# Attention normalisation moved to token-major layout, with a head transpose, a one-step-later output projection and a shifted LayerNorm/router schedule

A Trainium2 kernel in raw Bass, reviewed for correctness before it was run.

## The reference

~~~python
import numpy as np
import jax
import jax.numpy as jnp
def _softmax(x, axis=-1):
    return jax.nn.softmax(x, axis=axis)
def _gelu(x):
    return jax.nn.gelu(x, approximate=True)
def _silu(x):
    return jax.nn.silu(x)
def _sigmoid(x):
    return jax.nn.sigmoid(x)
def _layernorm(x, axis=-1, eps=1e-05):
    m = jnp.mean(x, axis=axis, keepdims=True)
    v = jnp.var(x, axis=axis, keepdims=True)
    return (x - m) / jnp.sqrt(v + eps)
def _scatter_add(tgt, idx, src, axis=0):
    return tgt.at[idx].add(src)
def _segment_sum(src, seg, n):
    return jax.ops.segment_sum(src, seg, n)
kernel_name = 'mk_seq_postln_d1_jaxref_r8_2f11e6'
def setup_inputs(seed: int=0):
    np.random.seed(seed)
    _w = jnp.asarray
    def _L0_attn_setup():
        import jax, jax.numpy as jnp
        import numpy as np
        EMBED = 128
        WIN = 128
        NUM_HEADS = 16
        HQ = 16
        HKV = 4
        HEAD_DIM = EMBED // NUM_HEADS
        G = HQ // HKV
        key = jax.random.key(seed)
        k = jax.random.split(key, 5)
        B, S = (1, 256)
        x = jax.random.normal(k[0], (B, S, EMBED), dtype=jnp.float32)
        Wq = jax.random.normal(k[1], (HQ * HEAD_DIM, EMBED), dtype=jnp.float32) * 0.02
        Wk = jax.random.normal(k[2], (HKV * HEAD_DIM, EMBED), dtype=jnp.float32) * 0.02
        Wv = jax.random.normal(k[3], (HKV * HEAD_DIM, EMBED), dtype=jnp.float32) * 0.02
        Wo = jax.random.normal(k[4], (EMBED, HQ * HEAD_DIM), dtype=jnp.float32) * 0.02
        return {'x': x, 'Wq': Wq, 'Wk': Wk, 'Wv': Wv, 'Wo': Wo}
    _L0_attn_in = _L0_attn_setup()
    def _L0_ffn_setup():
        import jax, jax.numpy as jnp
        import numpy as np
        TOP_K = 2
        key = jax.random.key(seed)
        ks = jax.random.split(key, 5)
        B, T, D, E, F = (2, 256, 128, 8, 256)
        scale_d = 1.0 / np.sqrt(D)
        scale_f = 1.0 / np.sqrt(F)
        return {'x': jax.random.normal(ks[0], (B, T, D), jnp.float32), 'kernel_router_DE': jax.random.normal(ks[1], (D, E), jnp.float32) * scale_d, 'kernel_gating_EDF': jax.random.normal(ks[2], (E, D, F), jnp.float32) * scale_d, 'kernel_up_EDF': jax.random.normal(ks[3], (E, D, F), jnp.float32) * scale_d, 'kernel_down_EFD': jax.random.normal(ks[4], (E, F, D), jnp.float32) * scale_f}
    _L0_ffn_in = _L0_ffn_setup()
    _d = {'L0_attn_x': _L0_attn_in['x'], 'L0_attn_Wq': _L0_attn_in['Wq'], 'L0_attn_Wk': _L0_attn_in['Wk'], 'L0_attn_Wv': _L0_attn_in['Wv'], 'L0_attn_Wo': _L0_attn_in['Wo'], 'L0_ffn_kernel_router_DE': _L0_ffn_in['kernel_router_DE'], 'L0_ffn_kernel_gating_EDF': _L0_ffn_in['kernel_gating_EDF'], 'L0_ffn_kernel_up_EDF': _L0_ffn_in['kernel_up_EDF'], 'L0_ffn_kernel_down_EFD': _L0_ffn_in['kernel_down_EFD']}
    _x0 = _d['L0_attn_x']
    _d['L0_attn_x'] = jax.random.normal(jax.random.fold_in(jax.random.key(seed), 1), (2, 2048, 128), dtype=_x0.dtype)
    del _x0
    return _d
def reference(L0_attn_x, L0_attn_Wq, L0_attn_Wk, L0_attn_Wv, L0_attn_Wo, L0_ffn_kernel_router_DE, L0_ffn_kernel_gating_EDF, L0_ffn_kernel_up_EDF, L0_ffn_kernel_down_EFD):
    def _L0_attn_ref(x, Wq, Wk, Wv, Wo):
        import jax, jax.numpy as jnp
        import numpy as np
        EMBED = 128
        WIN = 128
        NUM_HEADS = 16
        HQ = 16
        HKV = 4
        HEAD_DIM = EMBED // NUM_HEADS
        G = HQ // HKV
        B, S, _ = x.shape
        W = 2 * WIN + 1
        scale = 1.0 / np.sqrt(HEAD_DIM).astype(np.float32)
        Q = (x @ Wq.T).reshape(B, S, HKV, G, HEAD_DIM)
        K = (x @ Wk.T).reshape(B, S, HKV, HEAD_DIM)
        V = (x @ Wv.T).reshape(B, S, HKV, HEAD_DIM)
        offs = jnp.arange(W) - WIN
        idx = jnp.arange(S)[:, None] + offs[None, :]
        valid = (idx >= 0) & (idx < S)
        idxc = jnp.clip(idx, 0, S - 1)
        K_win = K[:, idxc]
        V_win = V[:, idxc]
        scores = jnp.einsum('bskgd,bswkd->bskgw', Q, K_win) * scale
        scores = jnp.where(valid[None, :, None, None, :], scores, jnp.float32(-jnp.inf))
        attn = jax.nn.softmax(scores, axis=-1)
        out = jnp.einsum('bskgw,bswkd->bskgd', attn, V_win)
        out = out.reshape(B, S, HQ * HEAD_DIM)
        return out @ Wo.T
    def _L0_ffn_ref(x, kernel_router_DE, kernel_gating_EDF, kernel_up_EDF, kernel_down_EFD):
        import jax, jax.numpy as jnp
        import numpy as np
        TOP_K = 2
        E = kernel_router_DE.shape[-1]
        x = x.astype(jnp.float32)
        router_logits_BTE = jnp.einsum('BTD,DE->BTE', x, kernel_router_DE)
        probs_BTE = jax.nn.softmax(router_logits_BTE.astype(jnp.float32), axis=-1)
        weights_BTX, indices_BTX = jax.lax.top_k(probs_BTE, TOP_K)
        norm_weights_BTX = jax.nn.softmax(weights_BTX, axis=-1)
        one_hot_BTXE = jax.nn.one_hot(indices_BTX, num_classes=E, dtype=jnp.float32)
        full_weights_BTE = jnp.sum(one_hot_BTXE * norm_weights_BTX[..., None], axis=2)
        gating_BTEF = jnp.einsum('BTD,EDF->BTEF', x, kernel_gating_EDF)
        fuse_BTEF = jax.nn.silu(gating_BTEF) * jnp.einsum('BTD,EDF->BTEF', x, kernel_up_EDF)
        down_BTED = jnp.einsum('BTEF,EFD->BTED', fuse_BTEF, kernel_down_EFD)
        out_BTD = jnp.einsum('BTED,BTE->BTD', down_BTED, full_weights_BTE)
        return out_BTD.astype(jnp.float32)
    x = L0_attn_x
    x = _layernorm(x + _L0_attn_ref(x, L0_attn_Wq, L0_attn_Wk, L0_attn_Wv, L0_attn_Wo), axis=-1)
    x = _layernorm(x + _L0_ffn_ref(x, L0_ffn_kernel_router_DE, L0_ffn_kernel_gating_EDF, L0_ffn_kernel_up_EDF, L0_ffn_kernel_down_EFD), axis=-1)
    return x
_drawn_inputs = setup_inputs
def setup_inputs(seed=0):
    import zlib
    import numpy as np
    out = dict(_drawn_inputs(seed))
    spreads = {}
    factors = {'L0_attn_Wq': 8.0, 'L0_attn_Wk': 8.0, 'L0_attn_Wv': 2.886}
    for name, (base, spread) in spreads.items():
        noise = np.random.default_rng([zlib.crc32(name.encode()), seed]).standard_normal(out[name].shape)
        drawn = base * np.exp(spread * noise) if base else spread * noise
        out[name] = jnp.asarray(drawn.astype(out[name].dtype))
    for name, factor in factors.items():
        out[name] = (out[name] * factor).astype(out[name].dtype)
    return out
~~~

## The kernel before

This version passed the check below.

Parts that the change does not touch are left out, as marked.

~~~python
from contextlib import ExitStack
import numpy as np
import concourse.bass as bass
from concourse import mybir
F32 = mybir.dt.float32
F32R = mybir.dt.float32r
BF16 = mybir.dt.bfloat16
I32 = mybir.dt.int32
ALU = mybir.AluOpType
ACT = mybir.ActivationFunctionType
AX = mybir.AxisListType
P = 128
D = 128
SEQ = 2048
NB = 2
TOK = NB * SEQ
NT = TOK // P
TPS = SEQ // P
KV, G, HD = 4, 4, 8
NR, NV = 2, 2
GT = 4 * P
NGR = TOK // GT
TC = G * P
E, F = 8, 256
FH = F // P
NH = E * FH
SCALE = 1.0 / float(np.sqrt(np.float32(HD)))
BIG = 1e30
EPS = 1e-5
RSQRT_SEED = 0x5F3759DF
KA, KB = 48, 50
RING = 8
RT_OPS = 23
RT_TILES = 8
LN2_OPS = 23
C_ID = 0
C_REV = C_ID + P
C_ADD = C_REV + E
C_DREP = C_ADD + 32
C_SEL = C_DREP + 32
C_VSEL = C_SEL + 2
C_BLK = C_VSEL + 2
C_ROW = C_BLK + 16
C_LO = C_ROW + 2
C_F32_END = C_LO + 2
C_ONEQ = C_F32_END
C_AL = C_ONEQ + P
C_AR = C_AL + 32
C_ONEK = C_AR + 32
C_BL = C_ONEK + P
C_BR = C_BL + 64
C_END = C_BR + 64
M_ONEQ, M_AL, M_AR, M_ONEK, M_BL, M_BR, M_END = (c - C_ONEQ for c in (C_ONEQ, C_AL, C_AR, C_ONEK, C_BL, C_BR, C_END))
FIRST = -2
# ... lines 55 to 62 left out
ITEMS = []
# ... lines 64 to 68 left out
AT = {it: n for n, it in enumerate(ITEMS)}
COUNT = {}
# ... lines 71 to 73 left out
N_A = sum(it[0] == "A" for it in ITEMS)
N_B = len(ITEMS) - N_A
# ... lines 76 to 83 left out
    return [pieces[n:n + 2] for n in range(0, len(pieces), 2)]
ROUND_AT = {}
for t_ in range(NT):
    for n_ in range(len(rounds(t_))):
        ROUND_AT[t_, n_] = len(ROUND_AT) + 1
ITEM_ROUND = {}
for t_ in range(NT):
    for n_, pieces_ in enumerate(rounds(t_)):
        for i_, half_ in pieces_:
            ITEM_ROUND[t_, i_] = max(ITEM_ROUND.get((t_, i_), 0), ROUND_AT[t_, n_])
B_LIST = [it for it in ITEMS if it[0] == "B"]
def ln_group(s):
    m = (s - 5) // 4
    return m if (s - 5) % 4 == 0 and 0 <= m < NGR else None
def x_tile(s):
    t = s - 6
    return t if 0 <= t < NT else None
def lg_group(s):
    m = (s - 10) // 4
    return m if (s - 10) % 4 == 0 and 0 <= m < NGR else None
def rt_batch(s):
    m = (s - 15) // 8
    return m if (s - 15) % 8 in (0, 1) and 0 <= m < NT // RT_TILES else None
def projected(s):
    for n in range(1, NGR):
        for what, at in (("q", max(4 * n - 7, FIRST)), ("k", 4 * n - 5), ("v", 4 * n - 4)):
            if s == at:
                return n, what
    return None
TAIL_END = NT + 9
SMALL, STEP_OF = {}, {}
for s_ in range(FIRST, TAIL_END):
    if 0 <= s_ + 1 < NT:
        SMALL["nm", s_ + 1] = len(SMALL) + 1
    if x_tile(s_) is not None:
        SMALL["x1T", x_tile(s_)] = len(SMALL) + 1
    if projected(s_) is not None:
        SMALL[projected(s_)[::-1]] = len(SMALL) + 1
    if lg_group(s_) is not None:
        SMALL["lg", lg_group(s_)] = len(SMALL) + 1
    for key_ in SMALL:
        STEP_OF.setdefault(key_, s_)
def k_ready(n):
    return 5 * n + 4
def attention_moe(nc, x, xT, wq, wk, wv, wo, wr, wg, wu, wd, consts, out, q_scr):
    with ExitStack() as ctx:
        def sb(name, shape, dt=F32):
            return ctx.enter_context(nc.sbuf_tensor(name, shape, dt))
        def sem(name):
            return ctx.enter_context(nc.semaphore(name))
        cst = sb("cst", [P, C_F32_END])
        mraw = sb("mraw", [P, M_END])
        ident = cst[:, C_ID:C_ID + P]
# ... lines 137 to 148 left out
        ql = sb("ql", [P, GT], F32R)
        ks = sb("ks", [P, GT])
        kh = sb("kh", [P, GT], F32R)
        kt = sb("kt", [P, GT])
        q = sb("q", [P, 2, 4, TC], F32R)
        kx = sb("kx", [P, SEQ // 32, NV, 32], F32R)
        vx = sb("vx", [P, SEQ // 64, NR, 32])
        probs = sb("probs", [P, RING, NR, GT])
        mp = sb("mp", [P, 2, 2, NR, 4, NV])
        nmz = sb("nmz", [P, 2, P], F32R)
        stage = sb("stage", [4 * KV, 2, P], F32R)
        po = sb("po", [P, GT])
        rden = sb("rden", [P, P])
        attT = sb("attT", [P, P])
        st6 = sb("st6", [P, 4, 6])
        mv = sb("mv", [P, 2, 4, 2])
        nw = sb("nw", [P, 2, 3, 4])
        x1T = sb("x1T", [P, TOK])
        lgs = sb("lgs", [P, NT, E])
        rt = sb("rt", [P, 8, RT_TILES, E])
        rs = sb("rs", [P, 11, RT_TILES])
        wt = sb("wt", [P, NT, E])
        xh = sb("xh", [P, 2, GT], F32R)
        xl = sb("xl", [P, 2, GT], F32R)
        raw = sb("raw", [P, 1024])
        gh = sb("gh", [P, E * F], F32R)
# ... lines 175 to 180 left out
        pX = [ctx.enter_context(nc.psum_tensor(f"pX{i}", [P, 2, 512], F32)) for i in range(3)]
        pV = ctx.enter_context(nc.psum_tensor("pV", [P, 512], F32))
        pM = ctx.enter_context(nc.psum_tensor("pM", [P, 512], F32))
# ... lines 184 to 234 left out
        s_out = sem("s_out")
        def wait(eng, s, n):
            if n > 0:
                eng.wait_ge(s, n)
        def pair(item):
            return pX[AT[item] % 3]
        def wait_pair(eng, item):
            n = AT[item] - 3
            if n >= 0:
                old = ITEMS[n]
                eng.wait_ge(a_max if old[0] == "A" else exp_done, COUNT[old])
        def tile(t):
            return z[:, t, :]
        NORMS = 12
        MOE_STEPS = {max(2 * i - 1, 0): NT + i for i in range(TAIL_END - NT)}
        block = ctx.enter_context(nc.Block())
        @block.sync
        def _(sp):
            xg = xT.rearrange("d (n t) -> d n t", t=2 * GT)
            sp.dma_start(xt[:, 0, :], xg[:, 0, :]).then_inc(xt_in, 16)
            sp.dma_start(wq_sb[:], wq).then_inc(s_wq, 16)
            sp.dma_start(wk_sb[:], wk).then_inc(s_wk, 16)
            sp.dma_start(cst[:], consts[:, 0:C_F32_END]).then_inc(s_cst, 16)
            sp.dma_start(wv_sb[:], wv).then_inc(s_wv, 16)
            sp.wait_ge(xt_in, 16)
            sp.dma_start(xt[:, 1, :], xg[:, 1, :]).then_inc(xt_in, 16)
            def queries_out(n):
                scr = q_scr[n % 2]
                wait(sp, q_in, 96 * n)
                for j, src in enumerate((qh, ql)):
                    sp.wait_ge(q_split, 2 * n + j + 1)
# ... lines 266 to 279 left out
            def step(s):
                if 0 <= s + 1 < NT:
                    a = s + 1
                    sp.wait_ge(m_evac, SMALL["nm", a])
                    wait(sp, nm_in, 64 * a)
                    for v in range(KV):
                        row = 64 * (v // 2) + KA + v % 2
# ... lines 287 to 289 left out
                for n in range(1, NGR):
# ... lines 291 to 294 left out
                    if s == 4 * n - 4 and n + 1 < NGR:
                        sp.wait_ge(m_evac, SMALL["v", n])
                        sp.wait_ge(xt_in, 16 * (n + 1))
                        sp.dma_start(xt[:, (n + 1) % 2, :], xg[:, n + 1, :]).then_inc(xt_in, 16)
                if s == FIRST:
                    sp.dma_start(wo_sb[:], wo).then_inc(s_wts, 16)
                    sp.dma_start(wr_sb[:], wr).then_inc(s_wts, 16)
                    sp.dma_start(z[:], x.rearrange("(t p) d -> p t d", p=P)).then_inc(s_z, 16)
                    sp.dma_start(wd_sb[:], wd).then_inc(s_wd, 16)
                if 2 <= s < 10 and s % 2 == 0:
                    c = (s - 2) // 2
                    wait(sp, s_split, 2 * c)
                    sp.dma_start(raw[:], (wg, wu)[c // 2][:, (c % 2) * 1024:(c % 2 + 1) * 1024]).then_inc(s_raw, 16)
            queries_out(0)
# ... lines 309 to 312 left out
            for b in range(NGR):
                sp.wait_ge(ln2_ops, b * LN2_OPS + LN2_OPS)
                sp.dma_start(out.rearrange("(t p) d -> p t d", p=P)[:, b * 4:b * 4 + 4, :],
                             z[:, b * 4:b * 4 + 4, :]).then_inc(s_out, 16)
            sp.wait_ge(s_out, 16 * NGR)
        @block.gpsimd
        def _(pool):
# ... lines 320 to 326 left out
            def spread_values(n):
                if n >= 4:
                    t = min(4 * (n - 4) + 4, TPS - 1)
                    pool.wait_ge(pv_done, ROUND_AT[t, len(rounds(t)) - 1])
                c0 = (8 * n) % (SEQ // 64)
                pool.tensor_tensor(
                    vx[:, c0:c0 + 8, :, 0:16], vs[:].rearrange("p c (a e) -> p c a e", a=NR),
                    cst[:, C_BLK:C_BLK + 16].rearrange("p (c a e) -> p c a e", c=1, a=1).broadcast_to([P, 8, NR, 16]),
                    ALU.mult).then_inc(v_done, 1)
            def project(n, what):
                if what == "k":
                    done = k_ready(n - 1)
                    pool.wait_ge(m_evac, SMALL["k", n])
                    pool.wait_ge(k_ops, done)
                    pool.tensor_copy(kh[:], ks[:]).then_inc(k_ops, 1)
                    pool.wait_ge(k_ops, done + 1)
                    pool.tensor_scalar(kt[:], kh[:].bitcast(F32), cst[:, C_LO:C_LO + 1], None, ALU.mult).then_inc(k_ops, 1)
                    pool.wait_ge(k_ops, done + 2)
                    pool.tensor_tensor(kh[:], ks[:], kt[:], ALU.subtract).then_inc(k_ops, 1)
                    pool.wait_ge(k_ops, done + 3)
                    if n >= 4:
                        pool.wait_ge(b_psum, b_done(min(4 * (n - 4) + 4, TPS - 1)))
                    for v in range(NV):
                        spread_keys(n, v).then_inc(k_ops, 1)
                if what == "q":
                    pool.wait_ge(m_evac, SMALL["q", n])
                    pool.wait_ge(q_out, 128 * n)
                    pool.tensor_copy(qh[:], qs[:]).then_inc(q_split, 1)
                    pool.wait_ge(q_split, 2 * n + 1)
                    pool.tensor_tensor(ql[:], qs[:], qh[:].bitcast(F32), ALU.subtract).then_inc(q_split, 1)
                if what == "v":
                    pool.wait_ge(m_evac, SMALL["v", n])
                    spread_values(n)
            pool.wait_ge(k_ops, 2)
# ... lines 361 to 364 left out
            def norm(m):
                a, y, h = (nw[:, m % 2, i, :] for i in range(3))
                pool.wait_ge(ln_seed, 2 * m + 2)
                for n in range(NORMS):
                    wait(pool, ln_ops, m * NORMS + n)
                    if n % 4 == 0:
                        op = pool.tensor_tensor(h, y, y, ALU.mult)
# ... lines 372 to 379 left out
                for i in range(4):
                    pool.tensor_scalar(tile(4 * m + i), tile(4 * m + i), mv[:, m % 2, i, 0:1], y[:, i:i + 1],
                                       ALU.subtract, ALU.mult).then_inc(x1_done, 1)
            def split_weights(c):
                hi, lo = ((gh, gl), (uh, ul))[c // 2]
                cols = slice((c % 2) * 1024, (c % 2 + 1) * 1024)
                pool.wait_ge(s_raw, 16 * c + 16)
                pool.tensor_copy(hi[:, cols], raw[:]).then_inc(s_split, 1)
                pool.wait_ge(s_split, 2 * c + 1)
                pool.tensor_tensor(lo[:, cols], raw[:], hi[:, cols].bitcast(F32), ALU.subtract).then_inc(s_split, 1)
            def split_tokens(b):
                pool.wait_ge(m_evac, SMALL["x1T", 4 * b + 3])
                if b >= 2:
                    pool.wait_ge(u_psum, (b - 1) * NH)
                cols = x1T[:, b * GT:(b + 1) * GT]
                pool.tensor_copy(xh[:, b % 2, :], cols).then_inc(xh_done, 1)
                pool.wait_ge(xh_done, b + 1)
                pool.tensor_tensor(xl[:, b % 2, :], cols, xh[:, b % 2, :].bitcast(F32),
# ... lines 398 to 412 left out
        def _(pe):
# ... lines 414 to 419 left out
            def scores_a(t, i):
# ... lines 421 to 439 left out
                else:
# ... lines 441 to 445 left out
                    for pr in range(NR):
                        mm = pe.matmul(bank[:, pr, 0:256].rearrange("p (a k) -> p a k", k=32),
                                       mask_rows(pr, M_ONEQ, M_ONEQ + P),
                                       mask_rows(pr, M_AR, M_AR + 32).rearrange("p (o k) -> p o k", o=1).broadcast_to([64, 8, 32]),
                                       start=False, stop=True, skip_group_check=True)
                mm.then_inc(a_psum, 1)
            def scores_b(t, i):
                item = ("B", t, i)
# ... lines 454 to 457 left out
                wait_pair(pe, item)
                def triangle(pr, a, b, cols):
                    return pe.matmul(bank[:, pr, a * P:b * P].rearrange("p (c g t) -> p c g t", g=G, t=32),
                                     mask_rows(pr, M_ONEK, M_ONEK + P),
# ... lines 462 to 475 left out
                else:
# ... lines 477 to 482 left out
                    for pr in range(NR):
                        mm = triangle(pr, 0 if left else 2, 4 if right else 2, M_BL if left else M_BR)
                mm.then_inc(b_psum, 1)
            def values(t, n):
                first = [True, True]
                if n == 0:
                    wait(pe, att_done, t)
                    need = t if last_of_batch(t) else t + 1
                    pe.wait_ge(v_done, need // 4 + 1)
                pieces = rounds(t)[n]
                pe.wait_ge(exp_done, max(COUNT["B", t, i] for i, half in pieces))
                c = 2 * (t % TPS)
                for part, (i, half) in enumerate(pieces):
# ... lines 496 to 499 left out
                    src = probs[:, (COUNT["B", t, i] - 1) % RING]
                    for pr in range(NR):
                        row = 32 * (2 * part + pr)
                        mm = pe.matmul(pV[row:row + 32, cols], vx[:, chunk, pr, :], src[:, pr, cols],
                                       start=n == 0, stop=True, skip_group_check=True)
                mm.then_inc(pv_done, 1)
            def maxima(a):
                pe.wait_ge(nm_done, a + 1)
                return pe.matmul(pM[:, 0:P], nmz[:, a % 2, :], identr[:], start=True, stop=True,
                                 skip_group_check=True)
            def sums(t):
                pe.wait_ge(oT_done, t + 1)
                for at, cols in ((0, C_ADD), (P, C_DREP)):
                    for g in range(G):
                        mm = pe.matmul(pV[32 * g:32 * g + 32, at:at + P], cst[:, cols:cols + 32],
                                       po[:].rearrange("p (c g t) -> p c g t", c=4, g=G)[:, :, g, :], start=at == 0, stop=True, skip_group_check=True)
                mm.then_inc(nd_psum, 1)
            def output(t):
                pe.wait_ge(att_done, t + 1)
                pe.matmul(pM[:, 256:384], attT[:], wo_sb[:], start=True, stop=True,
                          skip_group_check=True).then_inc(y_psum, 1)
            def turn(t):
                pe.wait_ge(x1_done, t + 1)
                return pe.transpose(pM[:, P:2 * P], tile(t), ident)
            def logits(m):
                pe.wait_ge(m_evac, SMALL["x1T", 4 * m + 3])
                for t in range(4 * m, 4 * m + 4):
                    mm = pe.matmul(pM[:, (t % 4) * E:(t % 4 + 1) * E], x1T[:, t * P:(t + 1) * P], wr_sb[:],
                                   start=t % 4 == 0, stop=True, skip_group_check=True)
                mm.then_inc(m_psum, 1)
            def tokens(n):
                return xt[:, n % 2, :].rearrange("p (c o k) -> p c o k", o=2, k=32)[:, :, 0, :]
            def values_of(bank, n):
# ... lines 533 to 536 left out
            def project(n, what):
# ... lines 538 to 542 left out
                else:
                    mm = values_of(pM, n)
                mm.then_inc(m_psum, 1)
            def a_item(t, i):
                if 0 <= t < NT and i in a_items(t):
                    scores_a(t, i)
            def b_item(t, i):
                if 0 <= t < NT and i in b_items(t):
                    scores_b(t, i)
            def has(t):
                return 0 <= t < NT
            def step(s):
                if s == FIRST:
                    pe.wait_ge(s_const, 4)
                if s == 1:
                    pe.wait_ge(s_wts, 32)
                a_item(s + 2, 0)
                b_item(s, 0)
                if has(s - 1):
                    for n in range(1, len(rounds(s - 1))):
                        values(s - 1, n)
                if has(s + 1) or x_tile(s) is not None:
                    wait(pe, z_done, min(s - 1, NT))
                    at = SMALL["nm", s + 1] if has(s + 1) else SMALL["x1T", x_tile(s)]
                    wait(pe, m_evac, at - 1)
                if has(s + 1):
                    mm = maxima(s + 1)
                if x_tile(s) is not None:
                    mm = turn(x_tile(s))
                if has(s + 1) or x_tile(s) is not None:
                    mm.then_inc(m_psum, int(has(s + 1)) + int(x_tile(s) is not None))
                a_item(s + 2, 1)
                b_item(s, 1)
                a_item(s + 2, 2)
                if has(s - 1):
                    sums(s - 1)
                if projected(s) is not None:
                    wait(pe, m_evac, SMALL[projected(s)[::-1]] - 1)
                    project(*projected(s))
                if lg_group(s) is not None:
                    pe.wait_ge(m_evac, SMALL["lg", lg_group(s)] - 1)
                    logits(lg_group(s))
                b_item(s, 2)
                a_item(s + 2, 3)
                b_item(s, 3)
                if has(s - 1):
                    wait(pe, m_evac, max((SMALL[key] for key in SMALL if STEP_OF[key] <= s), default=0))
                    output(s - 1)
                if has(s):
                    values(s, 0)
                a_item(s + 2, 4)
                b_item(s, 4)
            pe.wait_ge(xt_in, 16)
            pe.wait_ge(s_wq, 16)
            pe.matmul(pX[0][:, 0, :], wq_sb[:], tokens(0), start=True, stop=True, skip_group_check=True).then_inc(p0_psum, 1)
            pe.wait_ge(s_wk, 16)
            pe.matmul(pX[0][:, 1, :], wk_sb[:], tokens(0), start=True, stop=True, skip_group_check=True).then_inc(p0_psum, 1)
            pe.wait_ge(s_wv, 16)
            values_of(pX[1][:, 0, :], 0).then_inc(p0_psum, 1)
            pe.wait_ge(k_ops, k_ready(0))
            pe.wait_ge(q_split, 2)
            pe.wait_ge(v0_copied, 1)
            for s in range(FIRST, NT):
# ... lines 606 to 610 left out
            def gate_up(b, n):
                cols = slice(n * P, (n + 1) * P)
                def product(bank, hi, lo):
                    pe.matmul(bank, hi[:, cols], xh[:, b % 2, :], start=True, stop=False)
                    pe.matmul(bank, hi[:, cols], xl[:, b % 2, :], start=False, stop=False)
                    return pe.matmul(bank, lo[:, cols], xh[:, b % 2, :], start=False, stop=True)
                wait(pe, sg_done, b * NH + n - 1)
                wait(pe, h_done, b * NH + n - 1)
                product(pX[0][:, n % 2, :], gh, gl).then_inc(g_psum, 1)
                product(pX[1][:, n % 2, :], uh, ul).then_inc(u_psum, 1)
            def down(b, e):
                bank = pX[2][:, e % 2, :]
                wait(pe, h_done, b * NH + FH * e + FH)
                wait(pe, acc_done, b * E + e - 1)
                for t in range(4):
                    for f in range(FH):
                        n = FH * e + f
                        mm = pe.matmul(bank[:, t * P:(t + 1) * P], hid[:, n % 4, t * P:(t + 1) * P],
                                       wd_sb[:, n, :], start=f == 0, stop=f == FH - 1, skip_group_check=True)
                mm.then_inc(d_psum, 1)
            for b in range(NGR):
                pe.wait_ge(xl_done, b + 1)
# ... lines 633 to 642 left out
        def _(act):
# ... lines 644 to 651 left out
            act.activation(kx[:, 0:16, 0, :], kh[:].bitcast(F32).rearrange("p (c k) -> p c k", k=32), ACT.Identity,
                           bias=cst[:, C_SEL:C_SEL + 1], scale=cst[:, C_ROW:C_ROW + 1]).then_inc(k_ops, 1)
            act.copy(identr[:], ident).then_inc(s_const, 1)
            act.wait_ge(s_zero, 2)
            for v in range(NV):
                act.activation(vx[:, :, :, 16 + v], ident[:, 0:64].rearrange("p (c r) -> p c r", r=NR), ACT.Identity,
                               bias=cst[:, C_VSEL + v:C_VSEL + v + 1], scale=0.0).then_inc(s_const, 1)
            act.wait_ge(s_mask, 16)
            act.copy(mask[:], mraw[:]).then_inc(s_const, 1)
            def project(n, what):
                act.wait_ge(m_psum, SMALL[what, n])
                if what == "k":
                    act.wait_ge(k_ops, k_ready(n - 1))
                    act.activation(ks[:], pM[:], ACT.Copy).then_inc(m_evac, 1)
                elif what == "q":
                    act.wait_ge(q_split, 2 * n)
                    act.activation(qs[:], pM[:], ACT.Copy, scale=SCALE).then_inc(m_evac, 1)
                else:
                    act.wait_ge(v_done, n)
                    act.activation(vs[:].rearrange("p c e -> p (c e)"), pM[:, 0:256], ACT.Copy).then_inc(m_evac, 1)
            def exps(t, i):
                if not (0 <= t < NT and i in b_items(t)):
# ... lines 674 to 680 left out
                dst = probs[:, (n - 1) % RING]
                src = pair(item)
                if i == 4 and (first_of_batch(t) or last_of_batch(t)):
                    cols = slice(256, 512) if first_of_batch(t) else slice(0, 256)
                    act.activation(dst[:, :, cols], src[:, :, cols], ACT.Exp).then_inc(exp_done, 1)
                else:
                    act.activation(dst, src[:], ACT.Exp).then_inc(exp_done, 1)
            def step(s):
                exps(s, 0)
                if 0 <= s - 1 < NT:
                    act.wait_ge(pv_done, ROUND_AT[s - 1, len(rounds(s - 1)) - 1])
                    wait(act, nd_psum, s - 1)
                    act.copy(po[:], pV[:]).then_inc(oT_done, 1)
                if 0 <= s + 1 < NT:
                    a = s + 1
                    act.wait_ge(m_psum, SMALL["x1T", x_tile(s)] if x_tile(s) is not None else SMALL["nm", a])
                    wait(act, nm_in, 64 * (a - 1))
                    act.activation(stage[:, a % 2, :], pM[0:4 * KV, 0:P], ACT.Copy).then_inc(m_evac, 1)
                t = x_tile(s)
                if t is not None:
                    act.wait_ge(m_psum, SMALL["x1T", t])
                    act.copy(x1T[:, t * P:(t + 1) * P], pM[:, P:2 * P]).then_inc(m_evac, 1)
                exps(s, 1)
                if projected(s) is not None:
                    project(*projected(s))
                m = lg_group(s)
                if m is not None:
                    act.wait_ge(m_psum, SMALL["lg", m])
                    act.copy(lgs[:, 4 * m:4 * m + 4, :], pM[:, 0:4 * E].rearrange("p (t e) -> p t e", e=E)).then_inc(m_evac, 1)
                exps(s, 2)
                exps(s, 3)
                if rt_batch(s) is not None:
                    m = rt_batch(s)
                    if (s - 15) % 8 == 0:
                        act.wait_ge(rt_ops, m * RT_OPS + 2)
                        act.activation(rt[:, 1], rt[:, 0], ACT.Exp).then_inc(rt_exp, 1)
                    else:
                        act.wait_ge(rt_ops, m * RT_OPS + 17)
                        act.activation(rs[:, 7, :], rs[:, 6, :], ACT.Exp).then_inc(rt_exp, 1)
                exps(s, 4)
            for s in range(FIRST, NT):
                step(s)
            act.wait_ge(pv_done, ROUND_AT[NT - 1, 0])
            for b in range(NGR):
                for n in range(NH):
                    if b == 0 and n in MOE_STEPS:
                        step(MOE_STEPS[n])
                    if b == 0 and n == 0:
                        act.wait_ge(pv_done, len(ROUND_AT))
                    act.wait_ge(g_psum, b * NH + n + 1)
                    wait(act, h_done, b * NH + n - 1)
                    act.activation(sg[:, n % 2, :], pX[0][:, n % 2, :], ACT.Silu).then_inc(sg_done, 1)
        @block.vector
        def _(dve):
# ... lines 735 to 748 left out
            def each(v):
                return v.rearrange("p (t o) -> p t o", o=1).broadcast_to([P, RT_TILES, E])
            def rt_op(m, n):
                lg = lgs[:, m * RT_TILES:(m + 1) * RT_TILES, :]
                ls, ex, pr, eq, key, one1, one2, p2 = (rt[:, i] for i in range(8))
                mx, sm, ri, m1, km, m2, dm, e2, den, w1, w2 = (rs[:, i, :] for i in range(11))
                rev = cst[:, C_REV:C_REV + E].rearrange("p (o e) -> p o e", o=1).broadcast_to([P, RT_TILES, E])
                if n == 0:
                    dve.wait_ge(m_evac, SMALL["lg", 2 * m + 1])
                if n == 2:
                    dve.wait_ge(rt_exp, m * 2 + 1)
                if n == 17:
                    dve.wait_ge(rt_exp, m * 2 + 2)
                wait(dve, rt_ops, m * RT_OPS + n)
                def largest(dst, src):
                    return dve.tensor_reduce(dst, src, AX.X, ALU.max)
# ... lines 765 to 811 left out
            def largest_score(t, i):
# ... lines 813 to 817 left out
                if i == 0:
                    wait(dve, nm_done, t - 1)
                if i < 4:
                    c = 4 * (t % TPS)
                    n = (min(c + i + 4, SEQ // 32) - max(c + i - 4, 0)) * 32
                    dve.tensor_reduce(mp[:, t % 2, 0, :, i, :],
                                      src[:, :, 0:2 * n].rearrange("p r (c v k) -> p r v c k", v=NV, k=32),
                                      AX.XY, ALU.max).then_inc(a_max, 1)
                else:
                    dve.tensor_reduce(mp[:, t % 2, 1].rearrange("p r c v -> p r (c v)"),
                                      src[:, :, 0:256].rearrange("p r (a k) -> p r a k", k=32),
                                      AX.X, ALU.max).then_inc(a_max, 1)
            def negated(t):
                parts = 1 if last_of_batch(t) else 2
                dve.wait_ge(a_max, COUNT["A", t, a_items(t)[-1]])
                if t >= 2:
                    dve.wait_ge(m_psum, SMALL["nm", t - 2])
                dve.tensor_reduce(nmz[:, t % 2, 0:4 * KV].rearrange("p (r v c) -> p r c v", r=NR, v=NV),
                                  mp[:, t % 2, 0:parts].rearrange("p n r c v -> p r c v n"),
                                  AX.X, ALU.max, negate=True).then_inc(nm_done, 1)
            def step(s):
                t, a = s - 1, s + 2
                m, half = rt_batch(s), (s - 15) % 8
                largest_score(a, 0)
                if 0 <= t - 1 < NT:
                    dve.wait_ge(st_done, t)
                    dve.bn_aggr(mv[:, ((t - 1) // 4) % 2, (t - 1) % 4, :], st6[:, (t - 1) % 4, :]).then_inc(mv_done, 1)
                largest_score(a, 1)
                g = ln_group(s)
                if g is not None:
                    y = nw[:, g % 2, 1, :]
                    dve.wait_ge(mv_done, 4 * g + 4)
                    if g >= 2:
                        dve.wait_ge(x1_done, 4 * (g - 1))
                    dve.tensor_scalar(nw[:, g % 2, 0, :], mv[:, g % 2, :, 1], EPS, None, ALU.add).then_inc(ln_seed, 1)
                    dve.wait_ge(ln_seed, 2 * g + 1)
                    dve.tensor_scalar(y.bitcast(I32), nw[:, g % 2, 0, :].bitcast(I32), -0.5, float(RSQRT_SEED),
                                      ALU.mult, ALU.add).then_inc(ln_seed, 1)
                if m is not None and half == 0:
                    for n in range(0, 2):
                        rt_op(m, n)
                largest_score(a, 2)
                if 0 <= t < NT:
                    dve.wait_ge(nd_psum, t + 1)
                    wait(dve, att_done, t)
                    dve.reciprocal(rden[:], pV[:, P:2 * P]).then_inc(den_done, 1)
                    dve.wait_ge(den_done, t + 1)
                    wait(dve, y_psum, t)
                    dve.tensor_tensor(attT[:], pV[:, 0:P], rden[:], ALU.mult).then_inc(att_done, 1)
                if m is not None and half == 1:
                    for n in range(17, RT_OPS):
                        rt_op(m, n)
                largest_score(a, 3)
                largest_score(a, 4)
                if 0 <= a < NT:
                    negated(a)
                if 0 <= t < NT:
                    if t == 0:
                        dve.wait_ge(s_z, 16)
                    dve.wait_ge(y_psum, t + 1)
                    dve.tensor_tensor(tile(t), pM[:, 256:384], tile(t), ALU.add).then_inc(z_done, 1)
                if m is not None and half == 0:
                    for n in range(2, 9):
                        rt_op(m, n)
                if 0 <= t < NT:
                    if t >= 4:
                        dve.wait_ge(mv_done, t - 3)
                    dve.wait_ge(z_done, t + 1)
                    dve.bn_stats(st6[:, t % 4, :], tile(t)).then_inc(st_done, 1)
                if m is not None and half == 0:
                    for n in range(9, 17):
                        rt_op(m, n)
            dve.wait_ge(q_split, 1)
            dve.scalar_tensor_tensor(ql[:], pX[0][:, 0, :], SCALE, qh[:].bitcast(F32), ALU.mult,
                                     ALU.subtract).then_inc(q_split, 1)
            dve.wait_ge(k_ops, 1)
            dve.wait_ge(s_cst, 16)
            dve.scalar_tensor_tensor(kh[:], kh[:].bitcast(F32), cst[:, C_LO + 1:C_LO + 2], pX[0][:, 1, :], ALU.mult,
                                     ALU.add).then_inc(k_ops, 1)
            for s in range(FIRST, NT):
                step(s)
            def hidden(b, n):
                dve.wait_ge(sg_done, b * NH + n + 1)
                dve.wait_ge(u_psum, b * NH + n + 1)
                wait(dve, d_psum, b * E + (n - 4) // 2 + 1)
                dve.tensor_tensor(hid[:, n % 4, :], sg[:, n % 2, :], pX[1][:, n % 2, :], ALU.mult).then_inc(h_done, 1)
            def accumulate(b, e):
                bank = pX[2][:, e % 2, :]
                dve.wait_ge(d_psum, b * E + e + 1)
                wait(dve, acc_done, b * E + e)
                if e == 0 and b % 2 == 0:
                    dve.wait_ge(rt_ops, (b // 2 + 1) * RT_OPS)
# ... lines 910 to 913 left out
            def ln2_op(b, n):
                if n >= 8:
                    wait(dve, ln2_ops, b * LN2_OPS + n)
                if n < 4:
                    dve.bn_stats(st6[:, n, :], tile(b * 4 + n)).then_inc(ln2_ops, 1)
                elif n < 8:
                    dve.bn_aggr(mv[:, 0, n - 4, :], st6[:, n - 4, :]).then_inc(ln2_ops, 1)
                elif n < 19:
                    rsqrt_op(n - 8, mv[:, 0, :, 1])
                else:
                    i = n - 19
                    dve.tensor_scalar(tile(b * 4 + i), tile(b * 4 + i), mv[:, 0, i, 0:1], nw[:, 0, 1, i:i + 1],
                                      ALU.subtract, ALU.mult).then_inc(ln2_ops, 1)
            for b in range(NGR):
                for n in range(NH):
# ... lines 929 to 947 left out
            for n in range(LN2_OPS):
                if n == 0:
                    dve.wait_ge(acc_done, NGR * E)
                if n == 4:
                    dve.wait_ge(ln2_ops, (NGR - 1) * LN2_OPS + 4)
                ln2_op(NGR - 1, n)
def constants():
    cst = np.zeros((P, C_END), np.float32)
    cst[:, C_ID:C_ID + P] = np.eye(P)
    cst[:, C_REV:C_REV + E] = np.arange(E, 0, -1)
    for part in range(2):
        for pr in range(NR):
            base = 32 * (2 * part + pr)
            for v in range(NV):
                for e in range(HD):
                    cst[base + HD * v + e, C_ADD + (2 * pr + v) * HD + e] = 1.0
                    cst[base + 16 + v, C_DREP + (2 * pr + v) * HD + e] = 1.0
    for pr in range(NR):
        for v in range(NV):
            cst[64 * pr + KA + v, C_SEL + v] = 1.0
    for v in range(NV):
        cst[:, C_VSEL + v] = np.arange(P) // 32 % 2 == v
        cst[:, C_BLK + HD * v:C_BLK + HD * v + HD] = cst[:, C_VSEL + v:C_VSEL + v + 1]
    row = np.arange(P) % 64
    for v in range(NV):
        cst[:, C_ROW + v] = (row < KA) & (row // HD % 2 == v)
    cst[:, C_LO] = (row >= 32) & (row < KA)
    cst[:, C_LO + 1] = -cst[:, C_LO]
    k = np.arange(64)[:, None]
# ... lines 977 to 985 left out
def kernel(L0_attn_x, L0_attn_Wq, L0_attn_Wk, L0_attn_Wv, L0_attn_Wo, L0_ffn_kernel_router_DE,
# ... lines 987 to 1011 left out
    ins = [nc.dram_tensor(n, a.shape, mybir.dt.from_np(a.dtype), kind="ExternalInput").ap() for n, a in arrays.items()]
    out = nc.dram_tensor("out", (TOK, D), F32, kind="ExternalOutput").ap()
    q_scr = nc.dram_tensor("q_scr", (2, 2, NR, 16, GT // 32, G, 32), F32, kind="Internal").ap()
# ... lines 1015 to 1018 left out
~~~

## The change

The per-head sums now use the attention result as the stationary operand. Each token lands on its own partition with 32 numerators and 4 denominators per group, so the reciprocal covers 16 columns instead of 128. The normalised heads are transposed on the PE into the free quarter of `pM`, copied by ScalarE into a double-buffered `attT`, and projected one step later. The residual, LayerNorm, transpose, logits and router stages each move back one step to match, and the tail gains one step.

~~~diff
--- before.py
+++ after.py
@@ -35,10 +35,10 @@
 LN2_OPS = 23
 C_ID = 0
 C_REV = C_ID + P
 C_ADD = C_REV + E
-C_DREP = C_ADD + 32
-C_SEL = C_DREP + 32
+C_DEN = C_ADD + 32
+C_SEL = C_DEN + KV
 C_VSEL = C_SEL + 2
 C_BLK = C_VSEL + 2
 C_ROW = C_BLK + 16
 C_LO = C_ROW + 2
@@ -92,26 +92,26 @@
         for i_, half_ in pieces_:
             ITEM_ROUND[t_, i_] = max(ITEM_ROUND.get((t_, i_), 0), ROUND_AT[t_, n_])
 B_LIST = [it for it in ITEMS if it[0] == "B"]
 def ln_group(s):
-    m = (s - 5) // 4
-    return m if (s - 5) % 4 == 0 and 0 <= m < NGR else None
+    m = (s - 6) // 4
+    return m if (s - 6) % 4 == 0 and 0 <= m < NGR else None
 def x_tile(s):
-    t = s - 6
+    t = s - 7
     return t if 0 <= t < NT else None
 def lg_group(s):
-    m = (s - 10) // 4
-    return m if (s - 10) % 4 == 0 and 0 <= m < NGR else None
+    m = (s - 11) // 4
+    return m if (s - 11) % 4 == 0 and 0 <= m < NGR else None
 def rt_batch(s):
-    m = (s - 15) // 8
-    return m if (s - 15) % 8 in (0, 1) and 0 <= m < NT // RT_TILES else None
+    m = (s - 16) // 8
+    return m if (s - 16) % 8 in (0, 1) and 0 <= m < NT // RT_TILES else None
 def projected(s):
     for n in range(1, NGR):
         for what, at in (("q", max(4 * n - 7, FIRST)), ("k", 4 * n - 5), ("v", 4 * n - 4)):
             if s == at:
                 return n, what
     return None
-TAIL_END = NT + 9
+TAIL_END = NT + 10
 SMALL, STEP_OF = {}, {}
 for s_ in range(FIRST, TAIL_END):
     if 0 <= s_ + 1 < NT:
         SMALL["nm", s_ + 1] = len(SMALL) + 1
@@ -120,8 +120,10 @@
     if projected(s_) is not None:
         SMALL[projected(s_)[::-1]] = len(SMALL) + 1
     if lg_group(s_) is not None:
         SMALL["lg", lg_group(s_)] = len(SMALL) + 1
+    if 0 <= s_ - 1 < NT:
+        SMALL["att", s_ - 1] = len(SMALL) + 1
     for key_ in SMALL:
         STEP_OF.setdefault(key_, s_)
 def k_ready(n):
     return 5 * n + 4
@@ -157,10 +159,11 @@
         mp = sb("mp", [P, 2, 2, NR, 4, NV])
         nmz = sb("nmz", [P, 2, P], F32R)
         stage = sb("stage", [4 * KV, 2, P], F32R)
         po = sb("po", [P, GT])
-        rden = sb("rden", [P, P])
-        attT = sb("attT", [P, P])
+        rden = sb("rden", [P, G * KV])
+        att = sb("att", [P, P])
+        attT = sb("attT", [P, 2, P])
         st6 = sb("st6", [P, 4, 6])
         mv = sb("mv", [P, 2, 4, 2])
         nw = sb("nw", [P, 2, 3, 4])
         x1T = sb("x1T", [P, TOK])
@@ -245,9 +248,9 @@
                 eng.wait_ge(a_max if old[0] == "A" else exp_done, COUNT[old])
         def tile(t):
             return z[:, t, :]
         NORMS = 12
-        MOE_STEPS = {max(2 * i - 1, 0): NT + i for i in range(TAIL_END - NT)}
+        MOE_STEPS = {(i if i < 3 else 2 * i - 3): NT + i for i in range(TAIL_END - NT)}
         block = ctx.enter_context(nc.Block())
         @block.sync
         def _(sp):
             xg = xT.rearrange("d (n t) -> d n t", t=2 * GT)
@@ -508,17 +511,18 @@
                 return pe.matmul(pM[:, 0:P], nmz[:, a % 2, :], identr[:], start=True, stop=True,
                                  skip_group_check=True)
             def sums(t):
                 pe.wait_ge(oT_done, t + 1)
-                for at, cols in ((0, C_ADD), (P, C_DREP)):
-                    for g in range(G):
-                        mm = pe.matmul(pV[32 * g:32 * g + 32, at:at + P], cst[:, cols:cols + 32],
-                                       po[:].rearrange("p (c g t) -> p c g t", c=4, g=G)[:, :, g, :], start=at == 0, stop=True, skip_group_check=True)
+                for g in range(G):
+                    mm = pe.matmul(pV[:, 36 * g:36 * g + 36], po[:, g * P:(g + 1) * P], cst[:, C_ADD:C_ADD + 36],
+                                   start=g == 0, stop=True, skip_group_check=True)
                 mm.then_inc(nd_psum, 1)
+            def turn_heads(t):
+                pe.wait_ge(att_done, t + 1)
+                pe.transpose(pM[:, 384:512], att[:], ident).then_inc(m_psum, 1)
             def output(t):
-                pe.wait_ge(att_done, t + 1)
-                pe.matmul(pM[:, 256:384], attT[:], wo_sb[:], start=True, stop=True,
-                          skip_group_check=True).then_inc(y_psum, 1)
+                return pe.matmul(pM[:, 256:384], attT[:, t % 2, :], wo_sb[:], start=True, stop=True,
+                                 skip_group_check=True)
             def turn(t):
                 pe.wait_ge(x1_done, t + 1)
                 return pe.transpose(pM[:, P:2 * P], tile(t), ident)
             def logits(m):
@@ -560,12 +564,13 @@
                 b_item(s, 0)
                 if has(s - 1):
                     for n in range(1, len(rounds(s - 1))):
                         values(s - 1, n)
-                if has(s + 1) or x_tile(s) is not None:
-                    wait(pe, z_done, min(s - 1, NT))
-                    at = SMALL["nm", s + 1] if has(s + 1) else SMALL["x1T", x_tile(s)]
-                    wait(pe, m_evac, at - 1)
+                if has(s + 1) or has(s - 2) or x_tile(s) is not None:
+                    wait(pe, m_evac, max((SMALL[key] for key in SMALL if STEP_OF[key] < s), default=0))
+                    wait(pe, z_done, min(s - 2, NT))
+                if has(s - 2):
+                    output(s - 2).then_inc(y_psum, 1)
                 if has(s + 1):
                     mm = maxima(s + 1)
                 if x_tile(s) is not None:
                     mm = turn(x_tile(s))
@@ -576,22 +581,25 @@
                 a_item(s + 2, 2)
                 if has(s - 1):
                     sums(s - 1)
                 if projected(s) is not None:
+                    wait(pe, z_done, s - 1)
                     wait(pe, m_evac, SMALL[projected(s)[::-1]] - 1)
                     project(*projected(s))
                 if lg_group(s) is not None:
+                    pe.wait_ge(z_done, min(s - 1, NT))
                     pe.wait_ge(m_evac, SMALL["lg", lg_group(s)] - 1)
                     logits(lg_group(s))
                 b_item(s, 2)
                 a_item(s + 2, 3)
                 b_item(s, 3)
+                a_item(s + 2, 4)
                 if has(s - 1):
-                    wait(pe, m_evac, max((SMALL[key] for key in SMALL if STEP_OF[key] <= s), default=0))
-                    output(s - 1)
+                    wait(pe, z_done, s - 1)
+                    wait(pe, m_evac, SMALL["att", s - 1] - 1)
+                    turn_heads(s - 1)
                 if has(s):
                     values(s, 0)
-                a_item(s + 2, 4)
                 b_item(s, 4)
             pe.wait_ge(xt_in, 16)
             pe.wait_ge(s_wq, 16)
             pe.matmul(pX[0][:, 0, :], wq_sb[:], tokens(0), start=True, stop=True, skip_group_check=True).then_inc(p0_psum, 1)
@@ -689,9 +697,10 @@
                 exps(s, 0)
                 if 0 <= s - 1 < NT:
                     act.wait_ge(pv_done, ROUND_AT[s - 1, len(rounds(s - 1)) - 1])
                     wait(act, nd_psum, s - 1)
-                    act.copy(po[:], pV[:]).then_inc(oT_done, 1)
+                    act.copy(po[:].rearrange("p (g c t) -> p c g t", g=G, c=4),
+                             pV[:].rearrange("p (c g t) -> p c g t", g=G, c=4)).then_inc(oT_done, 1)
                 if 0 <= s + 1 < NT:
                     a = s + 1
                     act.wait_ge(m_psum, SMALL["x1T", x_tile(s)] if x_tile(s) is not None else SMALL["nm", a])
                     wait(act, nm_in, 64 * (a - 1))
@@ -710,14 +719,18 @@
                 exps(s, 2)
                 exps(s, 3)
                 if rt_batch(s) is not None:
                     m = rt_batch(s)
-                    if (s - 15) % 8 == 0:
+                    if (s - 16) % 8 == 0:
                         act.wait_ge(rt_ops, m * RT_OPS + 2)
                         act.activation(rt[:, 1], rt[:, 0], ACT.Exp).then_inc(rt_exp, 1)
                     else:
                         act.wait_ge(rt_ops, m * RT_OPS + 17)
                         act.activation(rs[:, 7, :], rs[:, 6, :], ACT.Exp).then_inc(rt_exp, 1)
+                if 0 <= s - 1 < NT:
+                    act.wait_ge(m_psum, SMALL["att", s - 1])
+                    wait(act, y_psum, s - 2)
+                    act.copy(attT[:, (s - 1) % 2, :], pM[:, 384:512]).then_inc(m_evac, 1)
                 exps(s, 4)
             for s in range(FIRST, NT):
                 step(s)
             act.wait_ge(pv_done, ROUND_AT[NT - 1, 0])
@@ -834,16 +847,30 @@
                     dve.wait_ge(m_psum, SMALL["nm", t - 2])
                 dve.tensor_reduce(nmz[:, t % 2, 0:4 * KV].rearrange("p (r v c) -> p r c v", r=NR, v=NV),
                                   mp[:, t % 2, 0:parts].rearrange("p n r c v -> p r c v n"),
                                   AX.X, ALU.max, negate=True).then_inc(nm_done, 1)
+            def residual(t):
+                if 0 <= t < NT:
+                    if t == 0:
+                        dve.wait_ge(s_z, 16)
+                    dve.wait_ge(y_psum, t + 1)
+                    read = max((SMALL[key] for key in (("nm", t + 3), ("x1T", t - 5)) if key in SMALL), default=0)
+                    wait(dve, m_evac, read)
+                    dve.tensor_tensor(tile(t), pM[:, 256:384], tile(t), ALU.add).then_inc(z_done, 1)
+                    if t >= 4:
+                        dve.wait_ge(mv_done, t - 3)
+                    dve.wait_ge(z_done, t + 1)
+                    dve.bn_stats(st6[:, t % 4, :], tile(t)).then_inc(st_done, 1)
+            def aggregate(t):
+                if 0 <= t < NT:
+                    dve.wait_ge(st_done, t + 1)
+                    dve.bn_aggr(mv[:, (t // 4) % 2, t % 4, :], st6[:, t % 4, :]).then_inc(mv_done, 1)
             def step(s):
                 t, a = s - 1, s + 2
-                m, half = rt_batch(s), (s - 15) % 8
+                m, half = rt_batch(s), (s - 16) % 8
                 largest_score(a, 0)
-                if 0 <= t - 1 < NT:
-                    dve.wait_ge(st_done, t)
-                    dve.bn_aggr(mv[:, ((t - 1) // 4) % 2, (t - 1) % 4, :], st6[:, (t - 1) % 4, :]).then_inc(mv_done, 1)
                 largest_score(a, 1)
+                residual(t - 1)
                 g = ln_group(s)
                 if g is not None:
                     y = nw[:, g % 2, 1, :]
                     dve.wait_ge(mv_done, 4 * g + 4)
@@ -856,37 +883,29 @@
                 if m is not None and half == 0:
                     for n in range(0, 2):
                         rt_op(m, n)
                 largest_score(a, 2)
+                aggregate(t - 1)
                 if 0 <= t < NT:
                     dve.wait_ge(nd_psum, t + 1)
                     wait(dve, att_done, t)
-                    dve.reciprocal(rden[:], pV[:, P:2 * P]).then_inc(den_done, 1)
+                    nd = pV[:, 0:4 * 36].rearrange("p (g e) -> p g e", g=G)
+                    dve.reciprocal(rden[:].rearrange("p (g v) -> p g v", g=G), nd[:, :, 32:36]).then_inc(den_done, 1)
                     dve.wait_ge(den_done, t + 1)
-                    wait(dve, y_psum, t)
-                    dve.tensor_tensor(attT[:], pV[:, 0:P], rden[:], ALU.mult).then_inc(att_done, 1)
+                    wait(dve, m_psum, SMALL["att", t - 1] if t else 0)
+                    dve.tensor_tensor(att[:].rearrange("p (g v e) -> p g v e", g=G, v=KV),
+                                      nd[:, :, 0:32].rearrange("p g (v e) -> p g v e", v=KV),
+                                      rden[:].rearrange("p (g v o) -> p g v o", g=G, v=KV).broadcast_to([P, G, KV, HD]),
+                                      ALU.mult).then_inc(att_done, 1)
                 if m is not None and half == 1:
                     for n in range(17, RT_OPS):
                         rt_op(m, n)
                 largest_score(a, 3)
                 largest_score(a, 4)
                 if 0 <= a < NT:
                     negated(a)
-                if 0 <= t < NT:
-                    if t == 0:
-                        dve.wait_ge(s_z, 16)
-                    dve.wait_ge(y_psum, t + 1)
-                    dve.tensor_tensor(tile(t), pM[:, 256:384], tile(t), ALU.add).then_inc(z_done, 1)
                 if m is not None and half == 0:
-                    for n in range(2, 9):
-                        rt_op(m, n)
-                if 0 <= t < NT:
-                    if t >= 4:
-                        dve.wait_ge(mv_done, t - 3)
-                    dve.wait_ge(z_done, t + 1)
-                    dve.bn_stats(st6[:, t % 4, :], tile(t)).then_inc(st_done, 1)
-                if m is not None and half == 0:
-                    for n in range(9, 17):
+                    for n in range(2, 17):
                         rt_op(m, n)
             dve.wait_ge(q_split, 1)
             dve.scalar_tensor_tensor(ql[:], pX[0][:, 0, :], SCALE, qh[:].bitcast(F32), ALU.mult,
                                      ALU.subtract).then_inc(q_split, 1)
@@ -960,9 +979,9 @@
             base = 32 * (2 * part + pr)
             for v in range(NV):
                 for e in range(HD):
                     cst[base + HD * v + e, C_ADD + (2 * pr + v) * HD + e] = 1.0
-                    cst[base + 16 + v, C_DREP + (2 * pr + v) * HD + e] = 1.0
+                cst[base + 16 + v, C_DEN + 2 * pr + v] = 1.0
     for pr in range(NR):
         for v in range(NV):
             cst[64 * pr + KA + v, C_SEL + v] = 1.0
     for v in range(NV):
~~~

## The check

The check is the build for the chip, then a run in the instruction-level simulator with its race detector on. The run must end, and the outputs must be finite and agree with the reference within bounds. The ways it can end:

A. it passes
B. a data race: two accesses to the same memory (SBUF, PSUM or DRAM) that nothing orders, a PSUM bank conflict among them
C. a semaphore race: a wait that different increments can meet, or an increment or clear that is not ordered with a wait and can change what the wait sees
D. deadlock or hang: instructions wait on each other for ever, whether the build finds the cycle, the simulator stops, or the run times out
E. NaN or inf turns up in an output or on the way
F. wrong values: finite, but they differ from the reference by more than the check allows
G. a read of memory that was never written or still holds another tile's data, or an access out of bounds
H. the build refuses the kernel: no space, an operand or instruction that the hardware rules do not allow, or a check of the builder such as low-precision accumulation
I. the chip stops the program with an error

## The review, before the run

**`pM`, one PSUM bank shared by PE, ScalarE and VectorE (the riskiest place).** The PE writes it in this order in step s: output(s-2), maxima(s+1), turn(s-7), projection, logits, head transpose(s-1).
- Before output, PE waits for every `m_evac` key with `STEP_OF[key] < s` and for `z_done >= s-2`. All earlier ScalarE reads and the residual of tile s-3 are therefore over.
- Maxima and turn follow output with no wait. `y_psum` could release the VectorE read of 256:384 during them. `residual(t)` with t = s-2 also waits for `("nm", t + 3)` = nm(s+1) and `("x1T", t - 5)` = x1T(s-7). These are exactly the two writes and reads of that step, so there is no bank conflict.
- Projection, logits and head transpose each wait for `z_done` of s-1 (logits clamps at NT) and for `m_evac` one below their own key. The residual read and the preceding ScalarE read are done.
- The next residual waits for nm(s+2) or x1T(s-6). Both are numbered after att(s-1), so the two readers never overlap.

**Counts.** `SMALL` numbers nm, x1T, projection, lg, att in each step. PE increments `m_psum` and ScalarE increments `m_evac` in that same order. k and lg now fall in the same step (s = 11, 15, 19, 23); both engines take k first.

**`att`, `attT`, `rden`, `po`.**
- VectorE rewrites `att` after `m_psum >= SMALL["att", t-1]`.
- ScalarE rewrites slot (s-1)%2 of `attT` after `y_psum >= s-2`, which is output(s-3), the slot's last reader.
- `rden` is held by `att_done`.
- `po` is held by `nd_psum` and `oT_done`.

**`pV`.** Sums wait for the ScalarE copy. values(s,0) waits for `att_done >= s`. The first sums matmul covers all four quadrants and clears the bits, so g = 1..3 overwrite disjoint columns 36g..36g+35, 144 in all.

**Layout.** `po` is permuted to (g c t), so output partition c*32+t is the token. `C_DEN` directly follows `C_ADD`, and column 32+2*pr+v pairs with numerators (2*pr+v)*8+e. The transpose restores row 32g+8v+e, as `wo_sb` expects. All operands are fp32.

**Deadlock.**
- a4 moved ahead of the head transpose and waits for b2 three items back, an exp that needs nothing later. The relative A/B order is unchanged.
- The second router exp in ScalarE step s needs `rt_ops` from VectorE's step s-1 and, of the PE's step s, nothing later than b3. VectorE `rt_op(m, 17)` waits for it after issuing att, so turn_heads is not starved.
- `residual(s-2)` sits after `largest_score(a, 1)`. The projection's `z_done` wait needs only PE work already issued.

**LayerNorm.** aggregate(4m+3) runs in step 4m+5, and ln_group is at 4m+6. The `mv` slot of tile s-2 was last read by the norm whose turn ran at PE step s-3. VectorE has seen later PE work through `y_psum`. `nw` is guarded by `x1_done`.

**Tail.** x1T 31 is at step 38, lg 7 at 39, and router batch 3 at 40 and 41; `TAIL_END` is 42. `MOE_STEPS` maps to keys 0, 1, 2, 3, 5, …, 15, distinct and below 16. The last norm seeds at step 34 (n = 2) before PE turns tile 28 at step 35 (n = 3).

**Space and instruction forms.** SBUF grows by about 464 bytes per partition. A tally of the tensors, with the hidden ones sized from their uses, gives about 197.6 KB against about 213 KB usable on the Trainium skill's SBUF page. The new multiply has three free dims, as the existing `spread_values` does, and only one PSUM input.

**Remaining doubt.** The Pool engine's step loop is not shown. It must reach step 34 for norm(7) and place the weight splits early enough for the SP queue. It presumably follows `ln_group` and `TAIL_END`. This schedule and the `pM` protocol deserve the least trust.

Chances: A 86%, B 5%, C 1%, D 4%, E 0.5%, F 1.5%, G 0.5%, H 1.3%, I 0.2%.

Forecast: A

## The result

The version passed the check. It also gave the right result on a Trainium2 chip.

## An earlier try

An earlier version of this change deadlocked:

~~~text
DeadlockException: Deadlock detected!
simulate(): machine quiescent with 25 timeline(s) still parked — deadlock:
  core 0 I-440: parked on SemWait { wait: SyncWait { sync_type: semaphore, id: 150, ant_name: Some("ln2_ops"), wait_mode: sem_ge_imm, wait_value: Some(138), wait_reg: None }, receive_overhead_ns: 0 }
  core 0 I-5188: parked on DeviceAcquire { device: Engine { engine: PE, component: WAIT_STAGE }, role: OTHER, parts: DeviceParts { mask: 65535, mode: 0 } }
  core 0 I-5188: parked on SemWait { wait: SyncWait { sync_type: semaphore, id: 147, ant_name: Some("h_done"), wait_mode: sem_ge_imm, wait_value: Some(102), wait_reg: None }, receive_overhead_ns: 29 }
  core 0 I-5189: parked on DeviceAcquire { device: Engine { engine: PE, component: WAIT_STAGE }, role: OTHER, parts: DeviceParts { mask: 65535, mode: 0 } }
  core 0 I-5190: parked on DeviceAcquire { device: Engine { engine: PE, component: WAIT_STAGE }, role: OTHER, parts: DeviceParts { mask: 65535, mode: 0 } }
  core 0 I-5191: parked on DeviceAcquire { device: Engine { engine: PE, component: WAIT_STAGE }, role: OTHER, parts: DeviceParts { mask: 65535, mode: 0 } }
[cut]
~~~

From that version to this one:

~~~diff
--- before.py
+++ after.py
@@ -243,19 +243,19 @@
             return pX[AT[item] % 3]
         def wait_pair(eng, item):
             n = AT[item] - 3
             if n >= 0:
                 old = ITEMS[n]
                 eng.wait_ge(a_max if old[0] == "A" else exp_done, COUNT[old])
         def tile(t):
             return z[:, t, :]
         NORMS = 12
-        MOE_STEPS = {max(2 * i - 1, 0): NT + i for i in range(TAIL_END - NT)}
+        MOE_STEPS = {(i if i < 3 else 2 * i - 3): NT + i for i in range(TAIL_END - NT)}
         block = ctx.enter_context(nc.Block())
         @block.sync
         def _(sp):
             xg = xT.rearrange("d (n t) -> d n t", t=2 * GT)
             sp.dma_start(xt[:, 0, :], xg[:, 0, :]).then_inc(xt_in, 16)
             sp.dma_start(wq_sb[:], wq).then_inc(s_wq, 16)
             sp.dma_start(wk_sb[:], wk).then_inc(s_wk, 16)
             sp.dma_start(cst[:], consts[:, 0:C_F32_END]).then_inc(s_cst, 16)
             sp.dma_start(wv_sb[:], wv).then_inc(s_wv, 16)
~~~

## Why

**The tail schedule.** This is the one place with a failed try on record, and the two versions differ only in the `MOE_STEPS` line. `NH` is 8 × 2 = 16, so n runs 0 to 15. `TAIL_END - NT` grew from 9 to 10.

With `max(2 * i - 1, 0)` the keys are 0, 1, 3, …, 15, 17. The last one, i = 9, maps step 41 to key 17. In ScalarE's loop, `if b == 0 and n in MOE_STEPS` never meets it. With nine entries the same formula ended at 15.

Step 41 is the second half of router batch 3, since (41 - 16) % 8 = 1. Its lost work is the exp of `rs[:, 6, :]` on ScalarE and `rt_op` 17 to 22 on VectorE. `rt_ops` then stops at 3 × 23 + 17 = 86.

In code order the missing increments belong to trip b = 0. The waiter comes later: `dve.wait_ge(rt_ops, (b // 2 + 1) * RT_OPS)` in `accumulate(6, 0)`, which asks for 92. VectorE waits for increments that were never issued; there is no cycle.

The log fits. In the PE code shown, `h_done` 102 occurs only in trip 6, as `gate_up` with n = 7 (96 + 7 - 1) or `down` with e = 2 (96 + 4 + 2). `ln2_ops` 138 matches the sync engine's output wait for b = 5. Both are downstream of VectorE. The log is cut before any `rt_ops` line, and VectorE's MoE loop is left out, so the middle link is counted rather than shown.

The new map gives keys 0, 1, 2, 3, 5, 7, 9, 11, 13, 15. Every tail step runs.

**Bank `pM`.** Output of tile s-2 now opens the step's writes to `pM`, followed by maxima and the token transpose in the same bank. `y_psum` alone would not hold VectorE's read of columns 256:384 behind the PE's next writes and ScalarE's reads. `wait(dve, m_evac, read)` closes this: for t = s-2, `("nm", t + 3)` and `("x1T", t - 5)` are the evacuations of that step's maxima and token transpose. Without it VectorE's read would be unordered with ScalarE's reads (not run).

In the other direction, `wait(pe, z_done, s - 1)` keeps projection and head transpose behind the residual read. A q or k projection writes over columns 256:384, so without that wait a residual could be lost (not run). The logits wait needs `min(s - 1, NT)`: group 7 is at step 39, and an unclamped 38 could never be met by 32 residuals (not run).

A later `start=True` matmul that writes other columns of the bank does not damage the finished output. The PSUM page of the Trainium skill states that only the status bits are cleared, never the data.

**LayerNorm shift.** `aggregate(4m+3)` now runs in step 4m+5, after the place where `ln_group` is handled. Had `ln_group` stayed at step 4m+5, `dve.wait_ge(mv_done, 4 * g + 4)` would precede its own increment on the same engine, a self-deadlock (not run). At 4m+6 it follows.

**Double-buffered `attT`.** The copy for tile s-1 waits for `y_psum` s-2, the output of tile s-3, which was the last reader of that slot. The projection one step later therefore reads a stable slot.

**Layout.** `po` is permuted to (g c t), so each sums matmul puts tokens on partitions. Columns 0 to 31 hold numerators by (v, e), and `C_DEN` fills 32 to 35. The first matmul's `start=g == 0` clears the bank's bits; the other three use disjoint columns. The transpose restores the row order of the old `attT`.

**Not settled.** The Pool step loop, VectorE's MoE loop and the item table are left out. No run removes any single wait, so each "not run" above is reasoning.

## On a chip

This version also gave the right result on a Trainium2 chip, so for the result seen nothing is left open. How far timing on a chip could still vary around `pM` is not shown; the PSUM page of the Trainium skill says that two engines on one bank and quadrant at once raise an error rather than being held back, so safety rests on the semaphore waits in the code.

## The review in hindsight

The forecast was right. The tail paragraph is the step that touches the known failure: it placed router batch 3 "at 40 and 41", `TAIL_END` at 42, and found the `MOE_STEPS` keys "distinct and below 16". That is exactly the condition the earlier try broke, with key 17. The review did not spell out what an unmet key costs: a step silently skipped and `rt_ops` six short of 92.

For `pM`, the decisive step was matching `("nm", t + 3)` and `("x1T", t - 5)` to the evacuations of the step's own maxima and token transpose.

One sentence is inexact: "Maxima and turn follow output with no wait." `maxima` waits on `nm_done` and `turn` on `x1_done`. Those guard operands, not the bank, so the conclusion stands.

The remaining doubt was put on the Pool loop and the `pM` protocol. The recorded failure came from the tail map, which the review had already closed by counting.

## What to carry to other kernels

When a software pipeline gains a stage, list every key of any table that places drain steps inside another loop, and check the largest against that loop's trip count. In a dict tested with `in`, as here, a key past the end raises nothing when the table is built; the step just never runs, and the hang can appear trips later at a wait for its increments. Count the final value of each semaphore that the last drain step raises against the last wait on it.
